# Gram-derived channel mixing, Sobel stage, 3x3 convolutions, group and batch normalization

A Trainium2 kernel in Tile, and a series of changes to it. Each change is traced through the code, then its result is given.

The main loop runs over steps and four quarters `q`; each quarter calls the stages in `starts` for every batch, then `section()`, the `last of` parts, the Gram work and `tick()`. Front mixes channels on TensorE with `abd`, normalizes on ScalarE into the three chunks of `xh`, runs `sobel` and stores to `x2_d`, while Layer2 and Layer3 accumulate 3x3 taps in the PSUM tiles `one` and `two`. Normalization coefficients come from generator chains that advance once per tick, pass their products through the PSUM tile `bank` and end in `small` or `stp` tiles in SBUF. The `InOrder` wrappers keep the instructions issued through them in traced order on each engine, the framework orders every dependency between engines with semaphore waits, and tiles of one tag share `bufs` slots. A last part turns `bn_sum` and `bn_sq` into the batch-normalization scale and shift.

## The inputs

The reference program's inputs, by name, type and shape:

~~~text
x: float32 [16, 64, 128, 128]
L0_conv_conv_w: float32 [64, 64]
L2_conv_W: float32 [64, 64, 3, 3]
L2_conv_b: float32 [64]
L3_conv_w_bin: float32 [64, 64, 3, 3]
L3_conv_w1x1: float32 [64, 64, 1, 1]
L3_conv_b1x1: float32 [64]
L3_conv_gamma: float32 [64]
L3_conv_beta: float32 [64]
~~~

## The kernel

This version passes the check below. Parts that the changes do not touch are left out, as marked.

~~~python
from collections import deque
from contextlib import ExitStack
import numpy as np
import concourse.bass as bass
import concourse.tile as tile
from concourse import mybir
from concourse._compat import with_exitstack
F32 = mybir.dt.float32
AF = mybir.ActivationFunctionType
ALU = mybir.AluOpType
AX = mybir.AxisListType
B, C, H, W = 16, 64, 128, 128
P = 128
HW = H * W
HH = H // 2
NP = H // 2
R = 8
NS = HH // R
EARLY = 3
CP = 4
GN_EPS = 1e-5
BN_EPS = 1e-5
TO_SLOTS = [(0, 0, 1, 0), (0, 1, 0, 0), (0, 1, 1, 1), (1, 0, 0, 1), (1, 0, 1, 2), (1, 1, 0, 2)]
TO_PAIRS = [(0, 0, 0, 1), (0, 0, 1, 0), (0, 1, 0, 0), (1, 0, 1, 2), (1, 1, 0, 2), (1, 1, 1, 1)]
PLANE = NP * W
def single(table, n):
    for o in range(2):
        planes = [i for m, i, half, _ in table if (m, half) == (n, o)]
        if len(planes) == 1:
            return o, planes[0]
NAMES = [("I", P), ("same", P), ("all", P), ("gavg", P), ("gmean", P), ("bnavg", P), ("Id", C), ("q", 1),
         ("keep0", 1), ("keep1", 1), ("left", 1), ("right", 1), ("I3", 3 * P), ("lower", 1), ("upper", 1), ("half", 2)]
AT = {}
K_END = 0
# ... lines 35 to 38 left out
    def __init__(self, tc, engine):
        self.tc, self.engine = tc, engine
    def __getattr__(self, name):
        call = getattr(self.engine, name)
        def ordered(*args, **kwargs):
            return self.tc.keep_in_program_order(call(*args, **kwargs))
        return ordered
# ... lines 46 to 49 left out
    def put(name, a):
        k[:, AT[name][0]:AT[name][1]] = a
# ... lines 52 to 72 left out
def tile_kernel(ctx: ExitStack, tc: tile.TileContext, x, cw_h, w2_t, b2, wbin_t, w1_t, b1, gamma, beta, consts, out):
    nc = tc.nc
    pe, dve, act, sp, pool = (InOrder(tc, e) for e in (nc.tensor, nc.vector, nc.scalar, nc.sync, nc.gpsimd))
    PSUM = bass.MemoryType.PSUM
    cpool = ctx.enter_context(tc.tile_pool(name="cpool", bufs=1))
    dram = ctx.enter_context(tc.tile_pool(name="dram", bufs=1, space=bass.MemoryType.DRAM))
    small = ctx.enter_context(tc.tile_pool(name="small", bufs=4))
    kc = cpool.tile([P, K_END], F32, name="kc")
    def k(name):
        return kc[:, AT[name][0]:AT[name][1]]
    def const(shape, name):
        return cpool.tile(shape, F32, name=name)
    cwh = const([P, C], "cwh")
    b2_sb, b1_sb, gamma_sb, beta_sb = (const([P, 1], n) for n in ("b2_sb", "b1_sb", "gamma_sb", "beta_sb"))
    bn_sum = cpool.tile([P, B * NS], F32, name="bn_sum")
    bn_sq = cpool.tile([P, B * NS], F32, name="bn_sq")
    x2_d = [dram.tile([W + (2 * C + 1) * PLANE], F32, name=f"x2_d{b}") for b in range(B)]
    x3_d = [dram.tile([C * HW], F32, name=f"x3_d{b}") for b in range(B)]
    y_d = [dram.tile([C * HW], F32, name=f"y_d{b}") for b in range(B)]
    def flat(ap):
        return ap.rearrange("p j w -> p (j w)")
    def halves(d, h, r0, n):
        v = d[0:C * HW].rearrange("(c r) -> c r", r=HW)
        return v[:, (h * HH + r0) * W:(h * HH + r0 + n) * W]
    def pairs(d, s):
        return d.rearrange("(c j s w) -> c j s w", j=NP, s=2, w=W)[:, :, s, :]
    def planes(d, shift=0):
        return d[W + shift:W + shift + 2 * C * PLANE].rearrange("(p j w) -> p j w", j=NP, w=W)
    wpool = ctx.enter_context(tc.tile_pool(name="wpool", bufs=1))
    xin = ctx.enter_context(tc.tile_pool(name="xin", bufs=2))
    work = ctx.enter_context(tc.tile_pool(name="work", bufs=2))
    ring = ctx.enter_context(tc.tile_pool(name="ring", bufs=2))
    stp = ctx.enter_context(tc.tile_pool(name="stp", bufs=2))
    ps_two = ctx.enter_context(tc.tile_pool(name="ps_two", bufs=2, space=PSUM))
    ps_one = ctx.enter_context(tc.tile_pool(name="ps_one", bufs=1, space=PSUM))
    ps_po = ctx.enter_context(tc.tile_pool(name="ps_po", bufs=1, space=PSUM))
    ps_g = ctx.enter_context(tc.tile_pool(name="ps_g", bufs=1, space=PSUM))
    ps_sm = ctx.enter_context(tc.tile_pool(name="ps_sm", bufs=1, space=PSUM))
    def sv(name, n=1):
        return small.tile([P, n], F32, tag=name, name=name)
    def cols(o):
        return slice(o * C, (o + 1) * C)
    last = [1]
    def small_product(dst, wt, src):
        for o in (1 - last[0], last[0]):
            pe.matmul(dst[cols(o)], wt[:, cols(o)], src, start=True, stop=True)
        last[0] = o
    bank = ps_sm.tile([P, 512], F32, name="bank")
    turn = [0]
    def sm(n, rows=P):
        if n > 8:
            return bank[0:rows, P:P + n]
        turn[0] = (turn[0] + 1) % 16
        return bank[0:rows, 8 * turn[0]:8 * turn[0] + n]
    xw = wpool.tile([P, W // 2, C + 1, 2], F32, name="xw")
    pool.memset(xw[:, :, C, :], 1.0)
    wb = ring.tile([P, (R + 1) * W + 2], F32, tag="v2", name="wb", bufs=3)
    wb = wb[0:C, 0:9 * C].rearrange("p (y x c) -> p y x c", y=3, x=3)
    w1 = ring.tile([P, R + 2, W], F32, tag="v3", name="w1")[0:C, 0, 0:C]
    sp.dma_start(kc[:, 0:P], consts[:, 0:P])
    pool.dma_start(kc[:, P:K_END], consts[:, P:K_END])
    for t, src in ((wb, wbin_t), (w1, w1_t), (cwh, cw_h)):
        pool.dma_start(t, src)
    junk = wpool.tile([P, R * W], mybir.dt.bfloat16, name="junk")
    wbd = wpool.tile([P, P], F32, name="wbd")
    pool.memset(wbd, 0.0)
    w2 = wpool.tile([P, 3, 3, P], F32, name="w2")
    w3 = wpool.tile([P, 3, 3, P], F32, name="w3")
    pool.memset(w3, 0.0)
    xh = wpool.tile([P, 3, R + 2, W + 2], F32, name="xh")
# ... lines 143 to 148 left out
    w0 = wpool.tile([P, P], F32, name="w0")
    pool.memset(w0, 0.0)
    d2, q2, d3 = [], None, None
    for name in ("d2a", "d2b", "q2", "d3"):
        t = wpool.tile([P, 2, CP, W + 2], F32, name=name)
# ... lines 154 to 160 left out
    def weights_of_layer_3(ky):
        pw = bank[C:P, 512 - 3 * C:512].rearrange("p (k c) -> p k c", k=3)
        for kx in range(3):
            pe.matmul(pw[:, kx, :], wb[:, ky, kx, :], w1, start=True, stop=True)
        for slot, i, o, kk in TO_PAIRS:
            if kk == ky:
                act.copy(w3[i * C:(i + 1) * C, slot, :, o * C:(o + 1) * C], pw)
    wm = wpool.tile([P, 3, P], F32, name="wm")
    packed = {}
    cross = wpool.tile([P, 2, C], F32, name="cross")
    def other_weights():
# ... lines 172 to 174 left out
        for name, w, table in (("pk2", w2, TO_SLOTS), ("pk3", w3, TO_PAIRS)):
            dve.tensor_add(w[:, 2], w[:, 0], w[:, 1])
            packed[name] = wpool.tile([P, 2, C], F32, name=name)
# ... lines 178 to 183 left out
        for n in range(2):
            o, i = single(TO_SLOTS, n)
            for kx in (1, 2):
                pool.tensor_copy(cross[cols(1 - i), kx - 1], w2[cols(i), n, kx, cols(o)])
    now = [0]
    chains = []
    turn_of = [0]
    VECTOR, TENSOR = 1, 0
    def when(who):
        while turn_of[0] % 2 != who:
            yield
    def tick():
        turn_of[0] += 1
        for c in list(chains):
            if next(c, chains) is chains:
                chains.remove(c)
    def rstd(mE, r, me, eps=0.0, root=None):
        dve.tensor_copy(me, mE)
        nv, va = sv("nv"), sv("va")
        dve.scalar_tensor_tensor(nv, me[:, 0:1], me[:, 0:1], me[:, 1:2], op0=ALU.mult, op1=ALU.subtract)
        pool.tensor_scalar(va, nv, -1.0, eps, op0=ALU.mult, op1=ALU.add)
        pool.tensor_tensor(r, va, k("half")[:, 0:1], op=ALU.pow)
        if root is not None:
            pool.tensor_tensor(root, va, k("half")[:, 1:2], op=ALU.pow)
        yield
    def coefficients(st, put, back=None):
        s2 = sv("s2", 2)
        dve.tensor_reduce(s2, st, axis=AX.X, op=ALU.add)
        yield
        yield from when(TENSOR)
        pm = sm(2)
        small_product(pm, k("gmean"), s2)
        yield
        co = sv("co", 2) if back is None else sv("co2", 6)
        me = sv("me", 2)
        r, mean = co[:, 0:1], me[:, 0:1]
        yield from rstd(pm, r, me, GN_EPS, None if back is None else co[:, 2:3])
        dve.scalar_tensor_tensor(co[:, 1:2], mean, -1.0, r, op0=ALU.mult, op1=ALU.mult)
        if back is not None:
            pool.tensor_add(co[:, 5:6], mean, back)
            pool.tensor_mul(co[:, 3:4], co[:, 2:3], k("left"))
            pool.tensor_mul(co[:, 4:5], co[:, 2:3], k("right"))
        put(co)
    lead = {}
    def gram_chain(b, pg):
        gs = stp.tile([P, C + 1], F32, tag="gs", name=f"gs_{b}", bufs=2)
        if b > 1:
            yield from when(VECTOR)
        if b > 2 * EARLY:
            dve.tensor_reduce(gs, pg.rearrange("p (j c) -> p c j", j=3), axis=AX.X, op=ALU.add)
        else:
            dve.tensor_copy(gs, pg)
        while b > 2 * EARLY and now[0] < NS * b - 4:
            yield
        if b > 1:
# ... lines 239 to 243 left out
        g = stp.tile([P, C + 1], F32, tag="g", name=f"g_{b}", bufs=1)
# ... lines 245 to 248 left out
        junk0 = stp.tile([P, C], F32, tag="junk0", name=f"junk0_{b}", bufs=1)
# ... lines 250 to 264 left out
        dd = stp.tile([P, 2, C], F32, tag="dd", name=f"dd_{b}", bufs=1)
# ... lines 266 to 273 left out
        t0 = stp.tile([P, C], F32, tag="t0", name=f"t0_{b}", bufs=1)
        dve.scalar_tensor_tensor(t0, pr[:, 0:C], vv[:, 0:1], g[:, 0:C], op0=ALU.mult, op1=ALU.subtract)
        cs = stp.tile([P, 2, C], F32, tag="cs", name=f"cs_{b}", bufs=1)
        for s in range(2):
            dve.scalar_tensor_tensor(cs[:, s, :], pr[:, C:2 * C], vv[:, 1:2], t0, op0=ALU.mult, op1=ALU.subtract)
        rc = stp.tile([P, C], F32, tag="rc", name=f"rc_{b}", bufs=1)
# ... lines 280 to 292 left out
        ad = stp.tile([P, C], F32, tag="ad", name=f"ad_{b}", bufs=1)
        dve.scalar_tensor_tensor(ad, pq, r2, k("Id"), op0=ALU.mult, op1=ALU.add)
        abd = stp.tile([P, P], F32, tag="abd", name=f"abd_{b}", bufs=EARLY + 3)
# ... lines 296 to 304 left out
        pp = stp.tile([P, 2, C], F32, tag="pp", name=f"pp_{b}", bufs=1)
# ... lines 306 to 331 left out
        co = stp.tile([P, 5], F32, tag="co1", name=f"co1_{b}", bufs=EARLY + 3)
# ... lines 333 to 335 left out
        lead[b] = abd, co
    def gram_product(pg, w, first, end):
        s = w % 2
        pe.matmul(
            pg[s * C:(s + 1) * C, :], xw[:, w // 2, 0:C, s], xw[:, w // 2, :, s],
            start=(w < first + 2), stop=(w >= end - 2),
        )
        last[0] = s
    def rows_to_columns(b, m, t):
        act.copy(
            xw[:, :, m * C // 8:(m + 1) * C // 8, :].rearrange("p w c t -> p c w t"),
            t.rearrange("p c (w t) -> p c w t", t=2),
        )
    rows = []
    def first_gram():
        pg = ps_g.tile([P, CP, W], F32, tag="g", name="pg_0")[:, 0, 0:C + 1]
# ... lines 352 to 355 left out
        for m in range(NS):
            t = ring.tile([P, 2, CP, W], F32, tag="x3", name=f"x_first_{m}", bufs=NS + 2)
# ... lines 358 to 361 left out
        for m in range(NS + 1):
            if m < NS:
                two = ps_two.tile([P, 2, CP, W], F32, tag="two", name=f"turned_{m}").rearrange("p a j w -> p (a j) w")
# ... lines 365 to 373 left out
        for m in range(NS):
            t = ring.tile([P, C // 8, W], F32, tag="x3", name=f"xr_1_{m}", bufs=NS + 2)
# ... lines 376 to 380 left out
    class Gram:
        first, last = 2, NS + 2
        def __init__(self, b):
            self.b, self.xr, self.w, self.parts = b, {}, 0, 0
# ... lines 385 to 398 left out
        def part(self, n):
# ... lines 400 to 402 left out
            if self.b <= 2 * EARLY:
                if self.w == 0:
                    self.pg = ps_g.tile([P, CP, W], F32, tag="g", name=f"pg_{self.b}")[:, 0, 0:C + 1]
# ... lines 406 to 413 left out
        def load(self, m):
            t = xin.tile([P, C // 8, W], F32, tag="xr", name=f"xr_{self.b}_{m}", bufs=3)
            sp.dma_start(t, x[self.b].rearrange("c h w -> h c w")[:, m * C // 8:(m + 1) * C // 8, :])
            self.xr[m] = t
        def half(self, r):
            if self.b == 2 and r == 0:
                for m in range(3):
# ... lines 421 to 429 left out
            if r - (self.b == 1) == 19:
                chains.append(gram_chain(self.b, self.pg))
    lo, hi = slice(0, C), slice(C, P)
    coefs2, coefs3 = {}, {}
    class Front:
        first, last = -3, NS
        def __init__(self, b):
            self.b, self.xs, self.po, self.x2 = b, {}, {}, {}
            self.four = b >= EARLY
            self.st = stp.tile([P, 2, NS], F32, tag="st2", name=f"st2_{b}")
        def chunk(self, i):
            return xh[:, (self.b * NS + i) % 3]
        def normalized(self, dst, src, rows=slice(0, P)):
            act.activation(dst, src, AF.Identity, bias=self.co[rows, 1:2], scale=self.co[rows, 0:1])
        def load(self, i):
            b = self.b
            t = xin.tile([P, R, W], F32, tag="x", name=f"x_{b}_{i}")
            if self.four:
                t = t.rearrange("p (h r) w -> p h r w", h=2)
                v = x[b].rearrange("c (h r) w -> c h (r w)", h=2)
                for g in range(2):
                    j = (i * R + g * CP) * W
                    sp.dma_start(t[cols(g)].rearrange("p h r w -> p h (r w)"), v[:, :, j:j + CP * W])
            else:
                for h in range(2):
                    sp.dma_start(flat(t[h * C:(h + 1) * C]), halves(x[b].rearrange("c h w -> (c h w)"), h, i * R, R))
            self.xs[i] = t
        def mix_four(self, i):
            for g, (pool, tag) in enumerate(((ps_po, "po"), (ps_g, "g"))):
                self.po[i, g] = pool.tile([P, CP, W], F32, tag=tag, name=f"po_{self.b}_{i}_{g}")
            t = self.xs.pop(i)
            for g in range(2):
                for h in range(2):
                    mixed.append((self.po[i, g][cols(h)], self.abd[cols(g), cols(g)], t[cols(g), h], True, True))
        def mix(self, i, g):
            if self.b == 0 and (i, g) in ((0, 1), (1, 0)):
                po = ps_two.tile([P, 2, CP, W], F32, tag="two", name=f"po_0_{i}_{g}")[:, 0]
            else:
                po = ps_po.tile([P, CP, W], F32, tag="po", name=f"po_{self.b}_{i}_{g}")
            small_product(po, self.abd, self.xs[i][:, g * CP:(g + 1) * CP, :])
            self.po[i, g] = po
        def prepare(self, i, g):
            po = self.po[i, g]
            self.normalized(self.chunk(i)[:, 1 + g * CP:1 + (g + 1) * CP, 1:1 + W], po)
            if g == 0 and i > 0:
                self.normalized(self.chunk(i - 1)[:, R + 1, 1:1 + W], po[:, 0, :])
            if g == 1 and i + 1 < NS:
                self.normalized(self.chunk(i + 1)[:, 0, 1:1 + W], po[:, CP - 1, :])
        def at(self, i, q):
            b = self.b
            if q == 0:
                if i == -3:
                    self.xe = xin.tile([P, W], F32, tag="xe", name=f"xe_{b}", bufs=1)
# ... lines 483 to 489 left out
                if 1 <= i:
                    self.store(i - 1)
                    act.activation(
                        junk.rearrange("p (j w) -> p j w", w=W), self.x2.pop(i - 1), AF.Square,
                        accum_out=self.st[:, 1, i - 1:i],
                    )
                if i == NS:
                    chains.append(coefficients(self.st, lambda co: coefs2.update({b: co}), b2_sb))
            if q == 1 and -2 <= i < NS - 2:
                if i == -2:
                    self.abd, self.co = lead.pop(b)
                if i == -2 and not self.four:
                    self.pe = ps_g.tile([P, CP, W], F32, tag="g", name=f"pe_{b}")[:, 0, :]
                    small_product(self.pe, self.abd, self.xe)
                if self.four:
                    self.mix_four(i + 2)
                else:
                    self.mix(i + 2, 0)
            if q == 3 and i == -2 and self.four:
                self.pe = ps_po.tile([P, CP, W], F32, tag="po", name=f"pe_{b}")[:, 0, :]
                small_product(self.pe, self.abd, self.xe)
            if (i, q) == ((-1, 0) if self.four else (-2, 2)):
                nc.gpsimd.memset(self.chunk(0)[lo, 0, :], 0.0)
                self.normalized(self.chunk(0)[hi, 0, 1:1 + W], self.pe[hi], hi)
                self.pel = small.tile([P, W], F32, tag="pel", name=f"pel_{b}", bufs=1)
                self.normalized(self.pel[lo], self.pe[lo], lo)
            if q == 2:
                if i == NS - 2:
                    nc.gpsimd.memset(self.chunk(NS - 1)[hi, R + 1, :], 0.0)
                    act.copy(self.chunk(NS - 1)[lo, R + 1, 1:1 + W], self.pel[lo])
            if 0 <= i < NS:
                self.sobel(i, q)
# ... lines 522 to 526 left out
        def sobel(self, i, q):
            b = self.b
            v = self.chunk(i)
            if q == "first of 0":
                self.u = work.tile([P, R + 1, W + 2], F32, tag="u", name=f"u_{b}_{i}")
                self.e = work.tile([P, R, W + 2], F32, tag="e", name=f"e_{b}_{i}", bufs=1)
# ... lines 533 to 555 left out
        def store(self, i):
            d = planes(x2_d[self.b]).rearrange("(c s) j w -> c s j w", s=2)
            for h in range(2):
                for s in range(2):
                    j0 = (h * HH + i * R) // 2
                    sp.dma_start(
                        d[:, s, j0:j0 + R // 2, :],
                        self.x2[i][h * C:(h + 1) * C].rearrange("p (j s) w -> p s j w", s=2)[:, s],
                    )
    def by_parity(t):
        if isinstance(t, tuple):
            return t
        v = t[:, 0:R, :].rearrange("p (j s) w -> p s j w", s=2)
        return v[:, 0], v[:, 1], t[:, 1:R + 1, :].rearrange("p (j s) w -> p s j w", s=2)[:, 1]
    def spread(rows, step):
        ap = list(rows.ap)
        return bass.AP(tensor=rows.tensor, offset=rows.offset, ap=[ap[0], [step, 2]] + ap[1:])
    def difference(d, even, odd, m=CP):
        dve.tensor_sub(d[:, :, 0:m, 1:1 + W], even[:, :, 0:m], odd.unsqueeze(1).to_broadcast([P, 2, CP, W])[:, :, 0:m])
    def taps(o, p, wts, srcs, pad=0):
        made = []
        for kx in (1, 0, 2):
            o0, o1 = (0, W) if kx == 1 else (1, W) if kx == 0 else (0, W - 1)
            for wt, src in zip(wts, srcs):
                made.append((
                    p[cols(o), :, o0:o1], wt[:, kx, cols(o)], src[:, :, o0 + kx - 1 + pad:o1 + kx - 1 + pad]
                ))
        return made
    held = [deque(), deque()]
    def emit(o):
        dst, wt, src, start, stop = held[o].popleft()
        pe.matmul(dst, wt, src, start=start, stop=stop)
        last[0] = o
    def both_layers(step):
        return starts[0][1] <= step < starts[1][1] + NS * B
    straight, across, mixed = [], [], []
    def section():
        while straight or across:
            for side in (straight, across):
                for dst, wt, src, start, stop in side[0:2]:
                    pe.matmul(dst, wt, src, start=start, stop=stop)
                    last[0] = 1
                del side[0:2]
        for dst, wt, src, start, stop in mixed:
            pe.matmul(dst, wt, src, start=start, stop=stop)
            last[0] = 1
        mixed.clear()
    def issue(halves):
        for o in range(2):
            for n, (dst, wt, src) in enumerate(halves[o]):
                held[o].append((dst, wt, src, n == 0, n + 1 == len(halves[o])))
        while held[0] and held[1]:
            o = 1 - last[0]
            emit(o)
            emit(1 - o)
    def issue_rest():
        while held[0] or held[1]:
            emit(1 - last[0] if held[1 - last[0]] else last[0])
    def products(p, wts, srcs):
        issue([taps(o, p, wts, srcs) for o in range(2)])
    def shared(p, wt, t, m=CP):
        products(p[:, 0:m], [wt], [by_parity(t)[1][:, 0:m]])
    def own(p, n, table, wt, d, pk, q=None, m=CP, both=None):
        d = d[:, n, 0:m]
        o, _ = single(table, n)
        some = [[], []]
        some[1 - o] = taps(1 - o, p[:, 0:m], [wt[:, n] if both is None else both], [d], 1)
        if q is not None:
            some[o] = [
                (p[cols(o), 0:m], pk[:, n], q[:, n, 0:m, 1:1 + W]),
                (p[cols(o), 0:m, 0:W - 1], wt[:, n, 2, cols(o)], d[:, :, 2:1 + W]),
            ]
        issue(some)
    def apart(two, table, wt, d):
        for kx in range(3):
            for n in range(2):
                o, i = single(table, n)
                straight.append((
                    two[cols(o), n], wt[cols(i), n, kx, cols(o)], d[cols(i), n, :, kx:kx + W], kx == 0, kx == 2,
                ))
    def apart_across(two, table, q, m):
        for kx in range(3):
            for n in range(2):
                o, i = single(table, n)
                w = W - 1 if kx == 2 else W
                wt = cross[cols(1 - i), kx - 1] if kx else packed["pk2"][cols(1 - i), n]
                across.append((
                    two[cols(o), n, 0:m, 0:w], wt, q[cols(1 - i), n, 0:m, kx + 1:kx + 1 + w], kx == 0, kx == 2,
                ))
    tiles3 = {}
    class Layer2:
        first, last = -2, NS
        def __init__(self, b):
            self.b, self.v, self.whole, self.edges, self.p = b, {}, {}, {}, {}
            self.st = stp.tile([P, 2, NS], F32, tag="st3", name=f"st3_{b}")
            tiles3[b] = []
        def load(self, i):
            b = self.b
            N = (R + 1) * W + 2
            t = ring.tile([P, N], F32, tag="v2", name=f"v2_{b}_{i}", bufs=3)
            for c0, c1, shift in ((0, C // 4, 1), (C // 4, C // 2, -1), (C // 2, C, 0)):
                cut = R * W + 1 - shift
                parts = [(0, i * R, N)] if i + 1 < NS else [(0, i * R, cut), (cut, -R, N)]
                for at, j, end in parts:
                    for s in range(2):
                        first = j * W + at - 1 + shift
                        src = x2_d[b][W + first:W + first + 2 * C * PLANE].rearrange("(c s n) -> s c n", s=2, n=PLANE)
                        sp.dma_start(t[s * C + c0:s * C + c1, at:end], src[s, c0:c1, 0:end - at])
            self.v[i] = t[:, 1:N - 1].rearrange("p (j w) -> p j w", w=W)
            self.whole[i] = t
# ... lines 666 to 680 left out
        def different(self, i):
            d, t = d2[i % 2], self.v[i]
            even, odd, _ = by_parity(t)
            difference(d, spread(even, 2 * W), odd, CP if i + 1 < NS else CP - 1)
            for n in range(2):
                _, k = single(TO_SLOTS, n)
                if not both_layers(now[0] + 1):
                    pool.dma_start(flat(q2[cols(k), n]), flat(d[cols(k), n]))
                pool.dma_start(
                    flat(q2[cols(1 - k), n])[:, 1:CP * (W + 2)], flat(d[cols(k), n])[:, 0:CP * (W + 2) - 1]
                )
        def done(self, co):
            edge = {}
            for half in ("lower", "upper"):
                edge[half] = sv(f"edge_{half}", 2)
                dve.tensor_scalar_mul(edge[half], co, k(half))
            coefs3[self.b] = co, edge
        def square(self, i):
            act.activation(
                junk, tiles3[self.b][i].rearrange("p s j w -> p (s j w)"), AF.Square,
                accum_out=self.st[:, 1, i:i + 1],
            )
        def at(self, i, q):
            b = self.b
            closing = i + 1 == NS
            m = CP - 1 if closing else CP
            if q == 0:
                if i == NS:
                    chains.append(coefficients(self.st, self.done))
                if 1 <= i:
                    two = self.p.pop(i - 1)[0]
                    e = self.edges.pop(i - 1).rearrange("p t (m n) -> p n m t", n=2)
                    ends = two[:, :, :, 0:W:W - 1]
                    dve.tensor_add(ends, ends, e)
                    x3 = ring.tile([P, 2, CP, W], F32, tag="x3", name=f"x3_{b}_{i - 1}", bufs=NS + 2)
# ... lines 716 to 721 left out
            if q == 1:
                if i == 0:
                    self.wi = stp.tile([P, 2, 3, P], F32, tag="wi", name=f"wi_{b}", bufs=1)
# ... lines 725 to 729 left out
                if -1 <= i < NS - 1:
# ... lines 731 to 734 left out
                    e = stp.tile([P, 2, R], F32, tag="edges", name=f"edges_{b}_{i + 1}", bufs=3)
                    for side, at in ((0, 0), (1, W + 1)):
                        for rows, j in ((lo, 1), (hi, 0)):
                            n = at + j * W
                            pool.tensor_scalar_mul(
                                e[rows, side], f[rows, n:n + (R - 1) * W + 1:W], self.co[rows, 3 + side:4 + side]
                            )
                    self.edges[i + 1] = e
# ... lines 743 to 746 left out
                if 0 <= i < NS:
                    self.two = ps_two.tile([P, 2, CP, W], F32, tag="two", name=f"two2_{b}_{i}")
                    if both_layers(now[0]):
                        apart_across(self.two, TO_SLOTS, q2, m)
            if q == 2:
                if 0 <= i < NS:
                    t = self.v[i]
                    one = ps_one.tile([P, CP, W], F32, tag="one", name=f"one2_{b}_{i}")
                    two = self.two
                    self.p[i] = two, one
                    shared(one, self.wi[:, 0], t, m)
                    if closing:
                        small_product(one[:, m, :], w0, t[:, R, :])
                    self.c = ring.tile([P, CP * W], F32, tag="c2", name=f"c2_{b}_{i}", bufs=1)
                    act.activation(self.c, flat(one), AF.Identity, bias=self.co[:, 5:6])
                if 1 <= i < NS:
                    self.square(i - 1)
                if 1 <= i:
                    self.store(i - 1)
            if q == 3:
                if 0 <= i < NS:
                    t = self.v.pop(i)
                    two, one = self.p[i]
                    both = self.wi[:, 1]
                    for n in range(2):
                        own(
                            two[:, n], n, TO_SLOTS, w2, d2[i % 2], packed["pk2"],
                            None if both_layers(now[0]) else q2, m, both,
                        )
                    if closing:
                        p = two[:, 1, m:CP]
                        issue([taps(0, p, [both], [t[:, R:R + 1, :]]), taps(1, p, [both], [t[:, R - 1:R, :]])])
                        p, srcs = two[:, 0, m:CP], [t[:, R - 2:R - 1, :], t[:, R - 1:R, :]]
                        issue([taps(0, p, [w2[:, 0], both], srcs), taps(1, p, [both, w2[:, 1]], srcs)])
            if q == "last of 0" and i == NS:
                self.square(i - 1)
            if q == "last of 3" and -1 <= i < NS - 1:
                self.different(i + 1)
    class Layer3:
        first, last = -1, NS
        def __init__(self, b):
            self.b, self.v, self.p, self.y = b, {}, {}, {}
        def prepare(self, i):
            b, tiles = self.b, tiles3[self.b]
            t = ring.tile([P, R + 2, W], F32, tag="v3", name=f"v3_{b}_{i}")
            self.v[i] = t[:, CP:2 * CP], t[:, 0:CP], t[:, CP + 1:R + 1]
            def norm(dst, src, co):
                act.activation(dst, src, AF.Identity, bias=co[:, 1:2], scale=co[:, 0:1])
            if i == 0:
                self.co, self.edge = coefs3.pop(b)
                norm(t[:, CP, :], tiles[NS - 1][:, 1, CP - 1, :], self.edge["lower"])
            else:
# ... lines 799 to 806 left out
        def twin(self):
            for n in range(2):
                _, i = single(TO_PAIRS, n)
                act.copy(d2[0][cols(i), n, :, 1:1 + W], d3[cols(i), n, :, 1:1 + W])
                act.copy(d2[0][cols(1 - i), n, :, 2:2 + W], d3[cols(i), n, :, 1:1 + W])
        def at(self, i, q):
            b = self.b
            n = b * NS + i
            if q == 0 and 0 <= i < NS:
                t = self.v[i]
                one = ps_one.tile([P, CP, W], F32, tag="one", name=f"one3_{b}_{i}")
                two = ps_two.tile([P, 2, CP, W], F32, tag="two", name=f"two3_{b}_{i}")
                self.p[i] = two, one
                shared(one, w3[:, 2], t)
                if not both_layers(now[0]):
                    own(two[:, 0], 0, TO_PAIRS, w3, d3, packed["pk3"], d2[0])
            if q == 1:
                if 0 <= i < NS:
                    two, one = self.p[i]
                    if both_layers(now[0]):
                        for k in range(2):
                            own(two[:, k], k, TO_PAIRS, w3, d3, None)
                        apart(two, TO_PAIRS, w3, d3)
                    else:
                        own(two[:, 1], 1, TO_PAIRS, w3, d3, packed["pk3"], d2[0])
                    self.v.pop(i)
                    self.c = ring.tile([P, CP * W], F32, tag="c3", name=f"c3_{b}_{i}", bufs=1)
                    act.activation(self.c, flat(one), AF.Identity, bias=b1_sb)
                if i + 1 < NS:
                    self.prepare(i + 1)
                if 1 <= i:
                    y = self.y.pop(i - 1)
                    for s in range(2):
                        for z in range(2):
                            v = pairs(y_d[b], s)[:, (i - 1) * R:i * R, :].rearrange("c (n z) w -> c z n w", z=2)
                            sp.dma_start(v[:, z], y[s * C:(s + 1) * C, z])
            if q == 2:
                if 0 <= i < NS:
                    y = ring.tile([P, 2, CP, W], F32, tag="y", name=f"y_{b}_{i}")
                    self.y[i] = y
                    two = self.p.pop(i)[0].rearrange("p s j w -> p s (j w)")
                    dve.scalar_tensor_tensor(
                        y.rearrange("p s j w -> p s (j w)"), two, 1.0,
                        self.c.unsqueeze(1).to_broadcast([P, 2, CP * W]),
                        op0=ALU.mult, op1=ALU.add, accum_out=bn_sum[:, n:n + 1],
                    )
                if i + 1 < NS:
                    even, odd, _ = self.v[i + 1]
                    difference(d3, spread(even, W), odd)
            if q == 3:
                if i + 1 < NS and not both_layers(now[0] + 1):
                    self.twin()
                if 0 <= i < NS:
                    act.activation(
                        junk, self.y[i].rearrange("p s j w -> p (s j w)"), AF.Square,
                        accum_out=bn_sq[:, n:n + 1],
# ... lines 863 to 865 left out
    def run(stage, b, i, q):
        if 0 <= b < B and stage.first <= i <= stage.last:
            if (stage, b) not in live:
                live[stage, b] = stage(b)
            live[stage, b].at(i, q)
# ... lines 871 to 878 left out
    N = R * W
    parts = [(b, q) for b in range(B) for q in range(C * HW // P // N)]
    room, loaded = deque(), deque()
    def whole(d, q):
        return d.rearrange("(p n) -> p n", p=P)[:, q * N:(q + 1) * N]
    def rest(pool, tag, shape, bufs, n=None):
        for m in range(bufs if n is None else n):
            t = pool.tile([P] + shape, F32, tag=tag, name=f"end_{tag}_{len(room)}", bufs=bufs)
            while len(t.shape) > 2:
                t = t.rearrange("p a b c -> p (a b) c" if len(t.shape) == 4 else "p a b -> p (a b)")
            room.append(t[:, 0:N])
    def slices(t, n):
        room.extend(t[:, j * N:(j + 1) * N] for j in range(n))
    fetched = [0]
    def fetch():
        n = fetched[0]
        if n < len(parts):
            b, q = parts[n]
            yt, rt = room.popleft(), room.popleft()
            sp.dma_start(yt, whole(y_d[b], q))
            sp.dma_start(rt, whole(x3_d[b], q))
            loaded.append((yt, rt))
            fetched[0] += 1
    for step in range(starts[2][1] - 2, steps):
        now[0] = step
        for q in range(4):
            for b in range(B):
                i = step - starts[2][1] - NS * b
                if 0 <= i < NS and q in (0, 2):
                    live[Front, b].sobel(i, f"first of {q}")
            for stage, at in starts:
                if stage is Front and q in (1, 3):
                    issue_rest()
                for b in range(B):
                    run(stage, b, step - at - NS * b, q)
            section()
            if q in (0, 3):
                for b in range(B):
                    run(Layer2, b, step - starts[1][1] - NS * b, f"last of {q}")
            for b in range(1, B):
                at, n = pace[b]
                if n == 1:
                    run(Gram, b, step - at, q)
                elif 0 <= step - at <= 5:
                    live.setdefault((Gram, b), Gram(b)).half(4 * (step - at) + q)
            first = starts[2][1]
            if step == first and q < 3:
                rows_to_columns(1, NS - 3 + q, rows[NS - 3 + q])
            if q == 1 and first + 2 <= step < first + 5:
                weights_of_layer_3(step - first - 2)
            if q == 1 and step == first + 5:
                other_weights()
            tick()
# ... lines 932 to 956 left out
    mv = cpool.tile([P, 2], F32, name="mv")
# ... lines 958 to 961 left out
    me = cpool.tile([P, 2], F32, name="me_bn")
    dve.tensor_copy(me, pm)
    var = cpool.tile([P, 1], F32, name="var_bn")
    dve.scalar_tensor_tensor(var, me[:, 0:1], me[:, 0:1], me[:, 1:2], op0=ALU.mult, op1=ALU.subtract)
    dve.tensor_scalar(var, var, -1.0, BN_EPS, op0=ALU.mult, op1=ALU.add)
    sd = cpool.tile([P, 1], F32, name="sd_bn")
    act.activation(sd, var, AF.Sqrt)
    r0 = cpool.tile([P, 1], F32, name="r0_bn")
    dve.reciprocal(r0, sd)
    e = cpool.tile([P, 1], F32, name="e_bn")
    dve.scalar_tensor_tensor(e, var, r0, r0, op0=ALU.mult, op1=ALU.mult)
    dve.tensor_scalar(e, e, -0.5, 1.5, op0=ALU.mult, op1=ALU.add)
    sc = cpool.tile([P, 1], F32, name="sc")
    dve.tensor_mul(sc, r0, e)
    dve.tensor_mul(sc, sc, gamma_sb)
    sh = cpool.tile([P, 1], F32, name="sh")
# ... lines 978 to 987 left out
def kernel(x, L0_conv_conv_w, L2_conv_W, L2_conv_b, L3_conv_w_bin, L3_conv_w1x1, L3_conv_b1x1, L3_conv_gamma,
# ... lines 989 to 991 left out
    def laid(a):
        return np.ascontiguousarray(a)
    def both(a):
        return laid(np.tile(np.asarray(a).reshape(C, -1), (2, 1)))
    def twice(a):
        return laid(np.repeat(np.asarray(a).reshape(C, -1), 2, axis=0))
# ... lines 998 to 1010 left out
    args = {
        n: nc.dram_tensor(f"in_{n}", a.shape, mybir.dt.from_np(a.dtype), kind="ExternalInput").ap()
        for n, a in given.items()
    }
    out = nc.dram_tensor("out_0", (B, C, H, W), F32, kind="ExternalOutput").ap()
# ... lines 1016 to 1020 left out
~~~

## The check

Each version is built for the chip and then run in the instruction-level simulator with its race detector on. The run must end, and the outputs must be finite and agree with the reference within bounds. A version can fail by a data race (a PSUM bank conflict among them), a semaphore race, a deadlock, NaN or inf, wrong values, a read of memory that it has not written, or a refusal by the build. The simulator fills memory that was never written with NaN and refuses most reads of bytes that still belong to an earlier tile. Tile gives a tile its slot at its first write; tiles of one tag take their slots in the order in which the code first writes them, while other ready work may be reordered; a deadlock over slots is found when the kernel is built.

## Change 1, to the kernel above

This one passes the check and is taken as given; a later change starts from it.

~~~diff
--- before.py
+++ after.py
@@ -118,8 +118,11 @@
             pe.matmul(dst[cols(o)], wt[:, cols(o)], src, start=True, stop=True)
         last[0] = o
     bank = ps_sm.tile([P, 512], F32, name="bank")
-    turn = [0]
+    turn = [0, 0]
     def sm(n, rows=P):
+        if n == 2 * NS:
+            turn[1] = (turn[1] + 1) % 3
+            return bank[0:rows, 512 - (turn[1] + 1) * n:512 - turn[1] * n]
         if n > 8:
             return bank[0:rows, P:P + n]
         turn[0] = (turn[0] + 1) % 16
@@ -198,7 +201,10 @@
             if next(c, chains) is chains:
                 chains.remove(c)
     def rstd(mE, r, me, eps=0.0, root=None):
-        dve.tensor_copy(me, mE)
+        if mE.shape[-1] == 2:
+            dve.tensor_copy(me, mE)
+        else:
+            dve.tensor_reduce(me, mE.rearrange("p (a n) -> p a n", a=2), axis=AX.X, op=ALU.add)
         nv, va = sv("nv"), sv("va")
         dve.scalar_tensor_tensor(nv, me[:, 0:1], me[:, 0:1], me[:, 1:2], op0=ALU.mult, op1=ALU.subtract)
         pool.tensor_scalar(va, nv, -1.0, eps, op0=ALU.mult, op1=ALU.add)
~~~

## Change 2, to the kernel above

~~~diff
--- before.py
+++ after.py
@@ -218,7 +218,7 @@
         me = sv("me", 2)
         r, mean = co[:, 0:1], me[:, 0:1]
         yield from rstd(pm, r, me, GN_EPS, None if back is None else co[:, 2:3])
-        dve.scalar_tensor_tensor(co[:, 1:2], mean, -1.0, r, op0=ALU.mult, op1=ALU.mult)
+        pool.tensor_scalar(co[:, 1:2], mean, r, -1.0, op0=ALU.mult, op1=ALU.mult)
         if back is not None:
             pool.tensor_add(co[:, 5:6], mean, back)
             pool.tensor_mul(co[:, 3:4], co[:, 2:3], k("left"))
~~~

The change computes `co[:, 1:2]` in `coefficients` with `pool.tensor_scalar`, taking `r` as a per-partition scalar, instead of `dve.scalar_tensor_tensor`. Two things are to be checked: whether the two multiplications give minus `mean` times `r` from operands that GpSimd can read, and whether the write of `co[:, 1:2]` is ordered after the writes of `me` and `r` and before every reader of `co`.

`mean` is `me[:, 0:1]` and `r` is `co[:, 0:1]`, columns of tiles from the `small` pool, which lies in SBUF; -1.0 is an immediate. `op0` forms `mean` times `r` and `op1` multiplies by -1.0, where the old line formed `mean` times -1.0 and then times `r`. A sign change is exact, so the value is the same. The only PSUM operand nearby is `mE`, and `dve.tensor_copy(me, mE)` reads it on VectorE. GpSimd therefore meets only SBUF operands, and it already takes a per-partition scalar in the `edges` loop of Layer2.

`me` is written by VectorE and `r` by `pool.tensor_tensor(r, va, k("half")[:, 0:1], op=ALU.pow)`, both in `rstd`, which finishes before this line is traced. The read of `me` is covered by a wait on VectorE: `va` already waits for `nv`, which VectorE writes after `me`. `r` comes from the preceding work of the same queue, and Tile tracks this read after the `pow`'s write and adds the wait that it needs. `put(co)` is the last line of the chain, so every outside reader of `co` is traced after the new write and waits for it.

Verdict: it passes the check.

Result: the version passed the check.

## Change 3, to the kernel above

~~~diff
--- before.py
+++ after.py
@@ -693,7 +693,7 @@
             edge = {}
             for half in ("lower", "upper"):
                 edge[half] = sv(f"edge_{half}", 2)
-                dve.tensor_scalar_mul(edge[half], co, k(half))
+                pool.tensor_scalar_mul(edge[half], co[:, 0:2], k(half))
             coefs3[self.b] = co, edge
         def square(self, i):
             act.activation(
~~~

The change computes the two `edge` tiles in `done` with `pool.tensor_scalar_mul` on `co[:, 0:2]` instead of `dve.tensor_scalar_mul` on `co`. Two things are to be checked: whether `co[:, 0:2]` holds exactly the scale and bias that `edge` needs, already written when GpSimd reads them, and whether the activations that read `self.edge` in `Layer3` are ordered after the GpSimd writes.

Layer2 appends `coefficients(self.st, self.done)`, so `back` is `None` and `co` is `sv("co", 2)`. `co[:, 0:2]` is the whole tile: column 0 is `r`, written by the GpSimd `pow` in `rstd`, and column 1 is minus `mean` times `r`, written by `dve.scalar_tensor_tensor`. Both are traced before `put(co)`, and `put` is `done`. The GpSimd multiplication therefore depends on the VectorE write of column 1 and waits for it. `co`, `edge[half]` and `k(half)`, a one-column slice of `kc`, are all in SBUF, which GpSimd can reach, and both old and new lines multiply two columns by one value per partition.

`Layer3.prepare` takes the pair with `self.co, self.edge = coefs3.pop(b)`. `coefs3[self.b]` is assigned after both multiplications, so `norm(t[:, CP, :], tiles[NS - 1][:, 1, CP - 1, :], self.edge["lower"])` is traced later than the writes, and ScalarE waits on GpSimd for bias and scale. Each batch still makes one tile of each edge tag, in the same order, so the four slots turn over as the trace expects.

Verdict: it passes the check.

Result: the version passed the check.

## Change 4, on top of change 1

~~~diff
--- before.py
+++ after.py
@@ -213,18 +213,16 @@
             pool.tensor_tensor(root, va, k("half")[:, 1:2], op=ALU.pow)
         yield
     def coefficients(st, put, back=None):
-        s2 = sv("s2", 2)
-        dve.tensor_reduce(s2, st, axis=AX.X, op=ALU.add)
         yield
         yield from when(TENSOR)
-        pm = sm(2)
-        small_product(pm, k("gmean"), s2)
+        pm = sm(2 * NS)
+        small_product(pm, k("gmean"), st.rearrange("p a n -> p (a n)"))
         yield
         co = sv("co", 2) if back is None else sv("co2", 6)
         me = sv("me", 2)
         r, mean = co[:, 0:1], me[:, 0:1]
         yield from rstd(pm, r, me, GN_EPS, None if back is None else co[:, 2:3])
-        dve.scalar_tensor_tensor(co[:, 1:2], mean, -1.0, r, op0=ALU.mult, op1=ALU.mult)
+        pool.tensor_scalar(co[:, 1:2], mean, r, -1.0, op0=ALU.mult, op1=ALU.mult)
         if back is not None:
             pool.tensor_add(co[:, 5:6], mean, back)
             pool.tensor_mul(co[:, 3:4], co[:, 2:3], k("left"))
@@ -699,7 +697,7 @@
             edge = {}
             for half in ("lower", "upper"):
                 edge[half] = sv(f"edge_{half}", 2)
-                dve.tensor_scalar_mul(edge[half], co, k(half))
+                pool.tensor_scalar_mul(edge[half], co[:, 0:2], k(half))
             coefs3[self.b] = co, edge
         def square(self, i):
             act.activation(
@@ -763,8 +761,6 @@
                     shared(one, self.wi[:, 0], t, m)
                     if closing:
                         small_product(one[:, m, :], w0, t[:, R, :])
-                    self.c = ring.tile([P, CP * W], F32, tag="c2", name=f"c2_{b}_{i}", bufs=1)
-                    act.activation(self.c, flat(one), AF.Identity, bias=self.co[:, 5:6])
                 if 1 <= i < NS:
                     self.square(i - 1)
                 if 1 <= i:
@@ -784,6 +780,9 @@
                         issue([taps(0, p, [both], [t[:, R:R + 1, :]]), taps(1, p, [both], [t[:, R - 1:R, :]])])
                         p, srcs = two[:, 0, m:CP], [t[:, R - 2:R - 1, :], t[:, R - 1:R, :]]
                         issue([taps(0, p, [w2[:, 0], both], srcs), taps(1, p, [both, w2[:, 1]], srcs)])
+            if q == "last of 2" and 0 <= i < NS:
+                self.c = ring.tile([P, CP * W], F32, tag="c2", name=f"c2_{b}_{i}", bufs=1)
+                act.activation(self.c, flat(self.p[i][1]), AF.Identity, bias=self.co[:, 5:6])
             if q == "last of 0" and i == NS:
                 self.square(i - 1)
             if q == "last of 3" and -1 <= i < NS - 1:
@@ -847,6 +846,10 @@
                             v = pairs(y_d[b], s)[:, (i - 1) * R:i * R, :].rearrange("c (n z) w -> c z n w", z=2)
                             sp.dma_start(v[:, z], y[s * C:(s + 1) * C, z])
             if q == 2:
+                alone = not both_layers(now[0] + 1)
+                if i + 1 < NS and alone:
+                    even, odd, _ = self.v[i + 1]
+                    difference(d3, spread(even, W), odd)
                 if 0 <= i < NS:
                     y = ring.tile([P, 2, CP, W], F32, tag="y", name=f"y_{b}_{i}")
                     self.y[i] = y
@@ -856,7 +859,7 @@
                         self.c.unsqueeze(1).to_broadcast([P, 2, CP * W]),
                         op0=ALU.mult, op1=ALU.add, accum_out=bn_sum[:, n:n + 1],
                     )
-                if i + 1 < NS:
+                if i + 1 < NS and not alone:
                     even, odd, _ = self.v[i + 1]
                     difference(d3, spread(even, W), odd)
             if q == 3:
@@ -918,7 +921,7 @@
                 for b in range(B):
                     run(stage, b, step - at - NS * b, q)
             section()
-            if q in (0, 3):
+            if q in (0, 2, 3):
                 for b in range(B):
                     run(Layer2, b, step - starts[1][1] - NS * b, f"last of {q}")
             for b in range(1, B):
~~~

The change multiplies the unreduced `st` by `gmean`, moves two coefficient operations to GpSimd, takes the `c2` activation after `section()`, and sometimes writes `d3` earlier. Two things are to be checked: whether each `pm` range of `bank` stays intact until `rstd` has reduced it, and whether the `c2` activation is traced after all products into `one` and before any reader of `self.c`.

`NS` is 8, so `st` flattens to 16 columns, and `sm(2 * NS)` rotates through columns 464-479, 480-495 and 496-511. Narrow ranges end at 128, and an `n > 8` range starts there, needing more than 336 columns to reach 464. `weights_of_layer_3` uses 320-511, last at step `first + 4`; the earliest `coefficients` chain is appended at `first + 8`. One `yield` separates product and reduction, so a range lives one tick. Front and Layer2 each append one chain per 32 ticks, so at most two ranges are live. The product is linear, so reducing afterwards gives the same `me` up to rounding.

In quarter 1 `issue_rest()` empties `held`. In quarter 2 `shared` queues three taps per half, `issue` emits all six, and the closing `small_product` is direct. All precede `section()` and `last of 2`. The chunk's `self.p` entry is popped to form `x3` in the next step's quarter 0, after the activation.

The earlier `difference` writes `d3`, whose products are emitted by quarter 1, and shares no operand with the `y` instruction it passes. The new GpSimd operands lie in SBUF.

Verdict: it passes the check.

Result: the version passed the check.

## Change 5, to the kernel above

~~~diff
--- before.py
+++ after.py
@@ -444,23 +444,16 @@
         def load(self, i):
             b = self.b
             t = xin.tile([P, R, W], F32, tag="x", name=f"x_{b}_{i}")
-            if self.four:
-                t = t.rearrange("p (h r) w -> p h r w", h=2)
-                v = x[b].rearrange("c (h r) w -> c h (r w)", h=2)
-                for g in range(2):
-                    j = (i * R + g * CP) * W
-                    sp.dma_start(t[cols(g)].rearrange("p h r w -> p h (r w)"), v[:, :, j:j + CP * W])
-            else:
-                for h in range(2):
-                    sp.dma_start(flat(t[h * C:(h + 1) * C]), halves(x[b].rearrange("c h w -> (c h w)"), h, i * R, R))
+            for h in range(2):
+                sp.dma_start(flat(t[h * C:(h + 1) * C]), halves(x[b].rearrange("c h w -> (c h w)"), h, i * R, R))
             self.xs[i] = t
-        def mix_four(self, i):
-            for g, (pool, tag) in enumerate(((ps_po, "po"), (ps_g, "g"))):
-                self.po[i, g] = pool.tile([P, CP, W], F32, tag=tag, name=f"po_{self.b}_{i}_{g}")
-            t = self.xs.pop(i)
-            for g in range(2):
-                for h in range(2):
-                    mixed.append((self.po[i, g][cols(h)], self.abd[cols(g), cols(g)], t[cols(g), h], True, True))
+        def mix_four(self, i, g):
+            pool, tag = ((ps_po, "po"), (ps_g, "g"))[g]
+            po = pool.tile([P, CP, W], F32, tag=tag, name=f"po_{self.b}_{i}_{g}")
+            t = self.xs[i][:, g * CP:(g + 1) * CP, :]
+            for h in range(2):
+                across.append((po[cols(h)], self.abd[cols(h), cols(h)], t[cols(h)], True, True))
+            self.po[i, g] = po
         def mix(self, i, g):
             if self.b == 0 and (i, g) in ((0, 1), (1, 0)):
                 po = ps_two.tile([P, 2, CP, W], F32, tag="two", name=f"po_0_{i}_{g}")[:, 0]
@@ -502,7 +495,9 @@
                     self.pe = ps_g.tile([P, CP, W], F32, tag="g", name=f"pe_{b}")[:, 0, :]
                     small_product(self.pe, self.abd, self.xe)
                 if self.four:
-                    self.mix_four(i + 2)
+                    for g in range(2):
+                        self.mix_four(i + 2, g)
+                    self.xs.pop(i + 2)
                 else:
                     self.mix(i + 2, 0)
             if q == 3 and i == -2 and self.four:
@@ -588,7 +583,10 @@
         last[0] = o
     def both_layers(step):
         return starts[0][1] <= step < starts[1][1] + NS * B
-    straight, across, mixed = [], [], []
+    def mixing():
+        i = now[0] - starts[2][1] - NS * EARLY
+        return -2 <= i < NS * (B - EARLY) - 2
+    straight, across = [], []
     def section():
         while straight or across:
             for side in (straight, across):
@@ -596,10 +594,6 @@
                     pe.matmul(dst, wt, src, start=start, stop=stop)
                     last[0] = 1
                 del side[0:2]
-        for dst, wt, src, start, stop in mixed:
-            pe.matmul(dst, wt, src, start=start, stop=stop)
-            last[0] = 1
-        mixed.clear()
     def issue(halves):
         for o in range(2):
             for n, (dst, wt, src) in enumerate(halves[o]):
@@ -626,21 +620,22 @@
                 (p[cols(o), 0:m, 0:W - 1], wt[:, n, 2, cols(o)], d[:, :, 2:1 + W]),
             ]
         issue(some)
-    def apart(two, table, wt, d):
-        for kx in range(3):
+    def apart(two, table, wt, d, kxs, first, end, m=CP):
+        for kx in kxs:
             for n in range(2):
                 o, i = single(table, n)
                 straight.append((
-                    two[cols(o), n], wt[cols(i), n, kx, cols(o)], d[cols(i), n, :, kx:kx + W], kx == 0, kx == 2,
+                    two[cols(o), n, 0:m], wt[cols(i), n, kx, cols(o)], d[cols(i), n, 0:m, kx:kx + W],
+                    kx == first, kx == end,
                 ))
-    def apart_across(two, table, q, m):
-        for kx in range(3):
+    def apart_across(two, table, q, kxs, first, end, m=CP):
+        for kx in kxs:
             for n in range(2):
                 o, i = single(table, n)
                 w = W - 1 if kx == 2 else W
                 wt = cross[cols(1 - i), kx - 1] if kx else packed["pk2"][cols(1 - i), n]
                 across.append((
-                    two[cols(o), n, 0:m, 0:w], wt, q[cols(1 - i), n, 0:m, kx + 1:kx + 1 + w], kx == 0, kx == 2,
+                    two[cols(o), n, 0:m, 0:w], wt, q[cols(1 - i), n, 0:m, kx + 1:kx + 1 + w], kx == first, kx == end,
                 ))
     tiles3 = {}
     class Layer2:
@@ -747,7 +742,11 @@
                 if 0 <= i < NS:
                     self.two = ps_two.tile([P, 2, CP, W], F32, tag="two", name=f"two2_{b}_{i}")
                     if both_layers(now[0]):
-                        apart_across(self.two, TO_SLOTS, q2, m)
+                        if mixing():
+                            apart_across(self.two, TO_SLOTS, q2, (0, 1), 0, None, m)
+                            apart(self.two, TO_SLOTS, w2, d2[i % 2], (2,), None, 2, m)
+                        else:
+                            apart_across(self.two, TO_SLOTS, q2, (0, 1, 2), 0, 2, m)
             if q == 2:
                 if 0 <= i < NS:
                     t = self.v[i]
@@ -826,7 +825,7 @@
                     if both_layers(now[0]):
                         for k in range(2):
                             own(two[:, k], k, TO_PAIRS, w3, d3, None)
-                        apart(two, TO_PAIRS, w3, d3)
+                        apart(two, TO_PAIRS, w3, d3, range(3), 0, 2)
                     else:
                         own(two[:, 1], 1, TO_PAIRS, w3, d3, packed["pk3"], d2[0])
                     self.v.pop(i)
~~~

The change loads `x` in one layout for all batches, queues the mixing products in `across`, and moves one tap of `Layer2` from `across` to `straight` while `mixing()` holds. Two things are to be checked: whether `section` emits each starting product into `two` before the `straight` tap that accumulates onto it, and whether `mix_four` fills `po` with the rows that `prepare` expects.

In quarter 1 Layer3 appends six taps to `straight`; Layer2 then appends taps 0 and 1 for both `n` to `across` and tap 2 for both to `straight`. `section` takes two from each list per round, so Layer2's tap 0 goes in round one, tap 1 in round two and tap 2 in round four. The starting product is emitted first. In `mix_four`, `po[cols(h)]` receives half `h`, rows `g * CP` onward, which is what `prepare` copies to `1 + g * CP`. Both places hold.

The row tiles decide. `single(TO_SLOTS, 0)` returns `(0, 1)`. Tap 1 has its weights at `cols(1 - i)`, partitions 0-63, and tap 2 at `cols(i)`, partitions 64-127. Both write `two[cols(0), 0]`, partitions 0-63 of one 512-column bank. The Trainium skill, page "PSUM — Partial Sum Buffer", says different row tiles cannot access one bank at the same time and that software must synchronize them. Between the two stand five matmuls and no wait on the completion of tap 1; program order on the PE queue does not stop row tiles overlapping. The writes into Layer2's `two` race.

Verdict: it fails with a data race.

Result: the version failed with a data race.

~~~text
PsumBankConflict: PSUM bank conflict (core 0): PE WRITE(two2_1_4_3351) and the earlier PE WRITE(two2_1_4_3351) both use PSUM bank 2, partitions 0-31, and nothing orders them: the earlier instruction is PE instruction #1456 and engine PE is only synchronized with PE instructions through #1435. PSUM collision: two Tensor Engine matmuls from different row tiles (stationary operands at SBUF partitions 0 and 64, tiling mode 64x64) write the same PSUM bank quadrant (partitions 0-63 and 0-63) without ordering. The PE array runs different row tiles of one tiling mode concurrently; on trn2 this is NRT error 1004 (PSUM_COLLISION) at 4 or more fp32 columns per matmul and silently wrong sums at 1-2 columns. Order the two with a semaphore wait, or put them on different banks. (neuron-cc's scheduler fences such pairs, in a pass concourse does not run; Tile serializes the accesses to each PSUM bank.)
[cut]
~~~

## Change 6, on top of change 4

~~~diff
--- before.py
+++ after.py
@@ -222,7 +222,7 @@
         me = sv("me", 2)
         r, mean = co[:, 0:1], me[:, 0:1]
         yield from rstd(pm, r, me, GN_EPS, None if back is None else co[:, 2:3])
-        pool.tensor_scalar(co[:, 1:2], mean, r, -1.0, op0=ALU.mult, op1=ALU.mult)
+        dve.scalar_tensor_tensor(co[:, 1:2], mean, -1.0, r, op0=ALU.mult, op1=ALU.mult)
         if back is not None:
             pool.tensor_add(co[:, 5:6], mean, back)
             pool.tensor_mul(co[:, 3:4], co[:, 2:3], k("left"))
~~~

The change computes `co[:, 1:2]` in `coefficients` with `dve.scalar_tensor_tensor` again instead of `pool.tensor_scalar`. Two things are to be checked: whether the VectorE instruction reads `r` only after GpSimd's `pow` has written it, and whether the later readers of `co`, among them the GpSimd products in `done`, wait for the VectorE write of `co[:, 1:2]`.

`r` is `co[:, 0:1]`, written in `rstd` by `pool.tensor_tensor(r, va, k("half")[:, 0:1], op=ALU.pow)`, and `rstd` yields only after tracing it. The VectorE line stands after `yield from rstd(...)`, so it is traced later, and its read of `r` depends on another engine's write and gets a semaphore wait. `mean` is `me[:, 0:1]`, written by the `tensor_reduce` on VectorE, a tracked dependency too. Of this chain's results the `pow` itself needs `va`, which comes from `nv`, an earlier VectorE instruction, so the two engines wait for each other in no circle. The value is `mean` times -1.0 times `r`, equal to the product it replaces.

The remaining lines of `coefficients` write columns 3, 4 and 5 on GpSimd and do not read column 1. `put(co)` is last. In Layer2 `put` is `done`, whose `pool.tensor_scalar_mul(edge[half], co[:, 0:2], k(half))` reads column 0 from its own engine and column 1 from VectorE; the second read carries a cross-engine wait. Activations that take `co` through `coefs2` or `coefs3` are traced after `put` and wait in the same manner.

Verdict: it passes the check.

Result: the version passed the check.

## Change 7, on top of change 4

~~~diff
--- before.py
+++ after.py
@@ -697,7 +697,7 @@
             edge = {}
             for half in ("lower", "upper"):
                 edge[half] = sv(f"edge_{half}", 2)
-                pool.tensor_scalar_mul(edge[half], co[:, 0:2], k(half))
+                dve.tensor_scalar_mul(edge[half], co, k(half))
             coefs3[self.b] = co, edge
         def square(self, i):
             act.activation(
~~~

The change computes the two `edge` tiles in `done` with `dve.tensor_scalar_mul` on the whole of `co` instead of `pool.tensor_scalar_mul` on `co[:, 0:2]`. Two things are to be checked: whether the `co` passed to `done` has the same two columns as each `edge` tile, and whether VectorE reads `co` only after GpSimd has written both columns.

`done` is passed only in `coefficients(self.st, self.done)`, where `back` is `None`, so its `co` is `sv("co", 2)`, a [P, 2] tile. The six-column `co2` belongs to the chain that Front appends with `b2_sb` and goes to `coefs2`. `edge[half]` is `sv(f"edge_{half}", 2)`, also [P, 2], and `k(half)` is one column of `kc`. The whole of `co` and `co[:, 0:2]` are thus the same elements, and all operands start at partition 0 in SBUF.

In the version it starts from, GpSimd writes column 0 with the `pow` in `rstd` and column 1 with `pool.tensor_scalar(co[:, 1:2], mean, r, -1.0, op0=ALU.mult, op1=ALU.mult)`. Both are traced before `put(co)` calls `done`, so the VectorE multiplications depend on them and wait on GpSimd's semaphore. Of this chain's results those GpSimd writes need `me` and `nv` from VectorE, which stand earlier in its queue, so no circle closes. `coefs3[self.b]` is filled after the multiplications, and the ScalarE reads of `self.edge` in `Layer3.prepare` follow that and wait on VectorE.

Verdict: it passes the check.

Result: the version passed the check.
